# A change to a kernel

A Trainium2 kernel in raw Bass. Each change is traced through the code before it is run; then its result is given, and at the end why.

## The inputs

From the reference program:

~~~python
kernel_name = 'mk_macaron_d1_jaxref_r8_023bc1'
_drawn_inputs = setup_inputs
def setup_inputs(seed: int=0):
    np.random.seed(seed)
    _w = jnp.asarray
    def _L0_attn_setup():
        import jax, jax.numpy as jnp
        import numpy as np
        KEY_DIM = 16
        key = jax.random.key(seed)
        k1, k2, k3, k4, k5 = jax.random.split(key, 5)
        B, N, D, H, KD, VD = (2, 256, 128, 16, 16, 64)
        return {'x': jax.random.normal(k1, (B, N, D), dtype=jnp.float32), 'query_proj': jax.random.normal(k2, (H, KD, D), dtype=jnp.float32) * 0.02, 'key_proj': jax.random.normal(k3, (H, KD, D), dtype=jnp.float32) * 0.02, 'value_proj': jax.random.normal(k4, (H, VD, D), dtype=jnp.float32) * 0.02, 'output_proj': jax.random.normal(k5, (D, H, VD), dtype=jnp.float32) * 0.02}
    _L0_attn_in = _L0_attn_setup()
    def _L0_ffn_setup():
        import jax, jax.numpy as jnp
        import numpy as np
        NS, L, H = (8, 256, 128)
        M, E, K = (512, 8, 2)
        EPS = 1e-09
        key = jax.random.key(seed)
        ks = jax.random.split(key, 5)
        s = 0.02
        return {'x': jax.random.normal(ks[0], (NS, L, H), jnp.float32), 'Wr': jax.random.normal(ks[1], (H, E), jnp.float32) * s, 'br': jnp.zeros((E,), jnp.float32), 'W1': jax.random.normal(ks[2], (E, H, M), jnp.float32) * s, 'b1': jnp.zeros((E, M), jnp.float32), 'W2': jax.random.normal(ks[3], (E, M, H), jnp.float32) * s, 'b2': jnp.zeros((E, H), jnp.float32)}
    _L0_ffn_in = _L0_ffn_setup()
    _d = {'L0_attn_x': _L0_attn_in['x'], 'L0_attn_query_proj': _L0_attn_in['query_proj'], 'L0_attn_key_proj': _L0_attn_in['key_proj'], 'L0_attn_value_proj': _L0_attn_in['value_proj'], 'L0_attn_output_proj': _L0_attn_in['output_proj'], 'L0_ffn_Wr': _L0_ffn_in['Wr'], 'L0_ffn_br': _L0_ffn_in['br'], 'L0_ffn_W1': _L0_ffn_in['W1'], 'L0_ffn_b1': _L0_ffn_in['b1'], 'L0_ffn_W2': _L0_ffn_in['W2'], 'L0_ffn_b2': _L0_ffn_in['b2']}
    _x0 = _d['L0_attn_x']
    _d['L0_attn_x'] = jax.random.normal(jax.random.fold_in(jax.random.key(seed), 1), (2, 1024, 128), dtype=_x0.dtype)
    del _x0
    return _d
def setup_inputs(seed=0):
    import zlib
    import numpy as np
    out = dict(_drawn_inputs(seed))
    spreads = {'L0_ffn_br': (0.0, 0.1), 'L0_ffn_b1': (0.0, 0.469), 'L0_ffn_b2': (0.0, 0.1)}
    factors = {'L0_attn_query_proj': 8.0,
     'L0_attn_key_proj': 8.0,
     'L0_attn_value_proj': 8.0,
     'L0_attn_output_proj': 8.0}
    for name, (base, spread) in spreads.items():
        noise = np.random.default_rng([zlib.crc32(name.encode()), seed]).standard_normal(out[name].shape)
        drawn = base * np.exp(spread * noise) if base else spread * noise
        out[name] = jnp.asarray(drawn.astype(out[name].dtype))
    for name, factor in factors.items():
        out[name] = (out[name] * factor).astype(out[name].dtype)
    return out
~~~

## The kernel

This version passes the check below.

~~~python
import concourse.bass as bass
from concourse import mybir
from contextlib import ExitStack
F32 = mybir.dt.float32
F32R = mybir.dt.float32r
ALU = mybir.AluOpType
ACT = mybir.ActivationFunctionType
AX = mybir.AxisListType
P = 128
D = 128
B, N = 2, 1024
TOK = B * N
NT = TOK // P
GR = TOK // 512
TPG = NT // GR
E, M = 8, 512
MC = M // P
H, KD, VD = 16, 16, 64
MT = N // P
NP = H // 2
PAIRS = B * NP
STEPS = PAIRS * MT
ERING, VRING, SLOTS = 8, 4, 3
LEAD = 5
LN_EPS = 1e-5
EPS = 1e-9
SCALE = float(KD) ** -0.5
C_ID, C_PRI = 0, P
C_W = P + E
def macaron_kernel(nc, x, cst, wqk, wv, wo, wr, br, w1, b1, w2, b2, out):
    ctx = ExitStack()
    with ctx:
        def sem(name):
            return ctx.enter_context(nc.semaphore(name))
        def sb(name, shape, dt, stack=ctx):
            return stack.enter_context(nc.sbuf_tensor(name, shape, dt))
        ps = ctx.enter_context(nc.psum_tensor("ps", [P, 8 * 512], F32))
        def bank(b, n=1):
            return ps[:, b * 512:(b + n) * 512]
        xt = sb("xt", [P, NT, D], F32)
        xhi = sb("xhi", [P, TOK], F32R)
        xlo = sb("xlo", [P, TOK], F32R)
        xn = sb("xn", [P, 2, TPG, D], F32)
        consts = sb("consts", [P, C_W], F32)
        ident = consts[:, C_ID:C_ID + P]
        priority = consts[:, C_PRI:C_PRI + E]
        stats = sb("stats", [P, NT, 6], F32)
        mv = sb("mv", [P, NT, 2], F32)
        rstd = sb("rstd", [P, NT], F32)
        mark = sb("mark", [P, 8], F32)
        mhalf = sb("mhalf", [P, TPG], F32)
        wr_sb = sb("wr_sb", [P, E], F32)
        br_sb = sb("br_sb", [P, E], F32)
        b1_sb = sb("b1_sb", [P, 2, MC], F32)
        b2_sb = sb("b2_sb", [P, E], F32)
        w1raw = sb("w1raw", [P, 2, M], F32)
        w2raw = sb("w2raw", [P, 2, MC * D], F32)
        w1hi = sb("w1hi", [P, 2, M], F32R)
        w1lo = sb("w1lo", [P, 2, M], F32R)
        w2hi = sb("w2hi", [P, 2, MC * D], F32R)
        w2lo = sb("w2lo", [P, 2, MC * D], F32R)
        ffn = ExitStack()
        gb = sb("gb", [P, 2, TOK], F32, ffn)
        hf = sb("hf", [P, MC, 512], F32, ffn)
        hhi = sb("hhi", [P, 2, MC, 512], F32R, ffn)
        xf = sb("xf", [P, TOK], F32, ffn)
        hlo = sb("hlo", [P, 2, MC, 512], F32R, ffn)
        ysc = sb("ysc", [P, 2, 512], F32, ffn)
        pr = sb("pr", [P, NT, E], F32, ffn)
        gw = sb("gw", [P, NT, E], F32, ffn)
        pick = sb("pick", [P, 2, NT, E], F32, ffn)
        rest = sb("rest", [P, NT, E], F32, ffn)
        rcol = sb("rcol", [P, NT], F32, ffn)
        col = sb("col", [P, NT], F32, ffn)
        gte = sb("gte", [P, E, NT], F32, ffn)
        gT = sb("gT", [P, P], F32, ffn)
        acc = sb("acc", [P, TOK], F32, ffn)
        ffn.close()
        att = ExitStack()
        oT1 = ExitStack()
        oT_b1 = sb("oT_b1", [P, NP, N], F32, oT1)
        oT1.close()
        V = sb("V", [P, NT, H * VD], F32, att)
        oT_b0 = sb("oT_b0", [P, NP, N], F32, att)
        oT = (oT_b0, oT_b1)
        qs = sb("qs", [P, 2, N], F32R, att)
        ks = sb("ks", [P, 2, N], F32R, att)
        wo_sb = sb("wo_sb", [P, NP, D], F32, att)
        vs = sb("vs", [P, VRING, 2 * VD], F32, att)
        nmax = sb("nmax", [P, ERING], F32, att)
        esum = sb("esum", [P, ERING], F32, att)
        rsum = sb("rsum", [P, 2 * VRING], F32, att)
        early = ExitStack()
        sthi = sb("sthi", [P, 4, 512], F32R, early)
        stlo = sb("stlo", [P, 4, 512], F32R, early)
        wqkraw = sb("wqkraw", [P, 4 * P], F32, early)
        wqkhi = sb("wqkhi", [P, 4 * P], F32R, early)
        wqklo = sb("wqklo", [P, 4 * P], F32R, early)
        wvraw = sb("wvraw", [P, H * VD], F32, early)
        wvhi = sb("wvhi", [P, H * VD], F32R, early)
        wvlo = sb("wvlo", [P, H * VD], F32R, early)
        early.close()
        ef = sb("ef", [P, ERING, N], F32, att)
        att.close()
        qkd = nc.dram_tensor("qk_parts", [2, H, 2, KD, TOK], F32, kind="Internal").ap()
        gd = [nc.dram_tensor(f"gates{f}", [P, P], F32, kind="Internal").ap() for f in range(2)]
        x_v = x.rearrange("b n d -> (b n) d").rearrange("(g t p) d -> g p t d", g=GR, p=P)
        out_v = out.rearrange("b n d -> (b n) d").rearrange("(g t p) d -> g p t d", g=GR, p=P)
        s_x = [sem(f"s_x{g}") for g in range(GR)]
        s_cst = sem("s_cst")
        s_fill = sem("s_fill")
        s_out = sem("s_out")
        class Norm:
            def __init__(self, k, src):
                self.k, self.src = k, src
                self.back = sem(f"n{k}_back")
                self.res = sem(f"n{k}_res")
                self.st = sem(f"n{k}_st")
                self.mv = sem(f"n{k}_mv")
                self.eps = sem(f"n{k}_eps")
                self.rstd = sem(f"n{k}_rstd")
                self.xn = sem(f"n{k}_xn")
                self.fwd = sem(f"n{k}_fwd")
                self.x32 = sem(f"n{k}_x32")
                self.hi = sem(f"n{k}_hi")
                self.lo = sem(f"n{k}_lo")
        norms = [Norm(0, None), Norm(1, acc), Norm(2, None), Norm(3, acc)]
        def back_bank(n, g):
            return g if n.k == 2 else (4, 5, 0, 1)[g]
        def back_pe(pe, n, g):
            for t in range(TPG):
                at = (g * TPG + t) * P
                last = nc.tensor.transpose(bank(back_bank(n, g))[:, t * P:(t + 1) * P], n.src[:, at:at + P], ident)
            last.then_inc(n.back, 1)
        def residual_dve(dve, n, g):
            dve.wait_ge(n.back, g - 1 if n.k == 2 else g + 1)
            xg = xt[:, g * TPG:(g + 1) * TPG, :]
            nc.vector.tensor_tensor(xg, xg, bank(back_bank(n, g)).rearrange("p (t d) -> p t d", d=D),
                                    ALU.add).then_inc(n.res, 1)
        def forward_pe(pe, n, g):
            pe.wait_ge(n.xn, g + 1)
            if g >= 2:
                pe.wait_ge(n.lo, g - 1)
            for t in range(TPG):
                last = nc.tensor.transpose(bank(6 + g % 2)[:, t * P:(t + 1) * P], xn[:, g % 2, t, :], ident)
            last.then_inc(n.fwd, 1)
        def norm_pe(pe, n, F):
            for g in range(GR + 1):
                if g < GR:
                    forward_pe(pe, n, g)
                if g > 0:
                    logits_pe(pe, F, g - 1)
        def high_act(act, n, g):
            cols = slice(g * 512, (g + 1) * 512)
            act.wait_ge(n.fwd, g + 1)
            if n.k != 1:
                nc.scalar.activation(xf[:, cols], bank(6 + g % 2), ACT.Copy).then_inc(n.x32, 1)
            nc.scalar.activation(xhi[:, cols], bank(6 + g % 2), ACT.Copy).then_inc(n.hi, 1)
        def norm_act(act, n):
            for g in range(GR):
                high_act(act, n, g)
        def norm_pool(pool, n):
            for g in range(GR):
                r = rstd[:, g * TPG:(g + 1) * TPG]
                pool.wait_ge(n.mv, g + 1)
                nc.gpsimd.tensor_scalar(r, mv[:, g * TPG:(g + 1) * TPG, 1], LN_EPS, None, ALU.add).then_inc(n.eps, 1)
                pool.wait_ge(n.eps, g + 1)
                nc.gpsimd.tensor_tensor(r, r, mhalf[:, :], ALU.pow).then_inc(n.rstd, 1)
        def statistics_dve(dve, n, g):
            if n.k == 0:
                dve.wait_ge(s_x[g], 16)
            elif n.k == 2 and g < 2:
                dve.wait_ge(s_res, TPG * (g + 1))
            else:
                residual_dve(dve, n, g)
                dve.wait_ge(n.res, g - 1 if n.k == 2 else g + 1)
            for t in range(g * TPG, (g + 1) * TPG):
                last = nc.vector.bn_stats(stats[:, t, :], xt[:, t, :])
            last.then_inc(n.st, 1)
            dve.wait_ge(n.st, g + 1)
            for t in range(g * TPG, (g + 1) * TPG):
                last = nc.vector.bn_aggr(mv[:, t, :], stats[:, t, :])
            last.then_inc(n.mv, 1)
        def scaled_dve(dve, n, g):
            dve.wait_ge(n.rstd, g + 1)
            if g >= 2:
                dve.wait_ge(n.fwd, g - 1)
            for t in range(TPG):
                a = g * TPG + t
                last = nc.vector.tensor_scalar(xn[:, g % 2, t, :], xt[:, a, :], mv[:, a, 0:1], rstd[:, a:a + 1],
                                               ALU.subtract, ALU.mult)
            last.then_inc(n.xn, 1)
        def low_dve(dve, n, g):
            cols = slice(g * 512, (g + 1) * 512)
            dve.wait_ge(n.hi, g + 1)
            nc.vector.tensor_tensor(xlo[:, cols], bank(6 + g % 2), xhi[:, cols].bitcast(F32),
                                    ALU.subtract).then_inc(n.lo, 1)
        def norm_dve(dve, n):
            done = 2 if n.k == 2 else 0
            for g in range(done, GR + 2):
                if g < GR:
                    statistics_dve(dve, n, g)
                if done <= g - 1 < GR:
                    scaled_dve(dve, n, g - 1)
                if g >= 2:
                    low_dve(dve, n, g - 2)
        class Ffn:
            def __init__(self, f, n, after):
                self.f, self.n, self.after = f, n, after
                self.logit = sem(f"f{f}_logit")
                self.sh = sem(f"f{f}_sh")
                self.ex = sem(f"f{f}_ex")
                self.lg = sem(f"f{f}_lg")
                self.chain = sem(f"f{f}_chain")
                self.g = sem(f"f{f}_g")
                self.gT = sem(f"f{f}_gT")
                self.gTs = sem(f"f{f}_gTs")
                self.gd = sem(f"f{f}_gd")
                self.acc0 = sem(f"f{f}_acc0")
                self.whi = sem(f"f{f}_whi")
                self.wready = sem(f"f{f}_wready")
                self.h = sem(f"f{f}_h")
                self.gelu = sem(f"f{f}_gelu")
                self.hi = sem(f"f{f}_hi")
                self.lo = sem(f"f{f}_lo")
                self.y = sem(f"f{f}_y")
                self.scaled = sem(f"f{f}_scaled")
                self.acc = sem(f"f{f}_acc")
                self.w = [sem(f"f{f}_w{u}") for u in range(2)]
                self.gb = [sem(f"f{f}_gb{u}") for u in range(2)]
                self.b1 = [sem(f"f{f}_b1{u}") for u in range(2)]
        ffns = [Ffn(0, norms[0], norms[1]), Ffn(1, norms[2], norms[3])]
        Y0 = A0 = 2
        S0 = L0 = 4
        SKEW = 3
        def load_expert(q, F, e, u):
            q.dma_start(w1raw[:, u, :], w1[bass.ds(e, 1), :, :].rearrange("a p n -> (a p) n")).then_inc(F.w[u], 16)
            q.dma_start(w2raw[:, u, :], w2[bass.ds(e, 1), :, :].rearrange("a p n -> (a p) n")).then_inc(F.w[u], 16)
        def load_gates(q, F, e, u):
            src = gd[F.f].rearrange("a b -> (a b)").rearrange("(e n) -> e n", e=E)[bass.ds(e, 1), :]
            q.dma_start(gb[:, u, :], src.broadcast_to([P, TOK])).then_inc(F.gb[u], 16)
        def load_bias(q, F, e, u):
            q.dma_start(b1_sb[:, u, :], b1[bass.ds(e, 1), :, :].rearrange("a p n -> (a p) n")).then_inc(F.b1[u], 16)
        def first_weights_sync(sp, F):
            for e in range(2):
                load_expert(sp, F, e, e)
                load_bias(sp, F, e, e)
        def first_weights_act(act, F):
            act.wait_ge(F.w[0], 32)
            high_weights(F, 0)
        def first_weights_pool(pool, F):
            pool.wait_ge(F.whi, 1)
            low_weights(F, 0)
        def high_weights(F, u):
            nc.scalar.activation(w1hi[:, u, :], w1raw[:, u, :], ACT.Copy)
            nc.scalar.activation(w2hi[:, u, :], w2raw[:, u, :], ACT.Copy).then_inc(F.whi, 1)
        def low_weights(F, u):
            nc.gpsimd.tensor_tensor(w1lo[:, u, :], w1raw[:, u, :], w1hi[:, u, :].bitcast(F32), ALU.subtract)
            nc.gpsimd.tensor_tensor(w2lo[:, u, :], w2raw[:, u, :], w2hi[:, u, :].bitcast(F32),
                                    ALU.subtract).then_inc(F.wready, 1)
        def ffn_sync(sp, F):
            sp.wait_ge(F.gTs, 1)
            sp.dma_start(gd[F.f], gT[:, :]).then_inc(F.gd, 16)
            sp.wait_ge(F.gd, 16)
            for e in range(2):
                load_gates(sp, F, e, e)
            with sp.Fori(0, E // 2 - 1) as i:
                for u in range(2):
                    sp.wait_ge(F.wready, i * 2 + (u + 1))
                    load_expert(sp, F, i * 2 + (u + 2), u)
                for u in range(2):
                    sp.wait_ge(F.gelu, i * 32 + 16 * (u + 1))
                    load_bias(sp, F, i * 2 + (u + 2), u)
                    sp.wait_ge(F.scaled, i * 8 + (S0 + 4 * (u + 1)))
                    load_gates(sp, F, i * 2 + (u + 2), u)
        def ffn_units(eng, body):
            body(0, True, False)
            with eng.Fori(1, E // 2 - 1) as i:
                body(i, False, False)
            body(E // 2 - 1, False, True)
        def next_expert(i, s):
            return s % GR == 0 and not (isinstance(i, int) and i == E // 2 - 1 and s >= GR)
        def logits_pe(pe, F, g):
            pe.wait_ge(F.n.x32, g + 1)
            for t in range(g * TPG, (g + 1) * TPG):
                last = nc.tensor.matmul(bank(5)[:, t * E:(t + 1) * E], xf[:, t * P:(t + 1) * P], wr_sb[:, :],
                                        start=True, stop=True)
            last.then_inc(F.logit, 1)
        def ffn_pe(pe, F):
            pe.wait_ge(F.n.lo, GR)
            def hidden(i, s, mc):
                u, tt = (s // GR) % 2, s % GR
                if tt == 0 and mc == 0:
                    pe.wait_ge(F.wready, i * 2 + (s // GR + 1))
                if not (isinstance(i, int) and i == 0 and s == 0):
                    pe.wait_ge(F.gelu, i * 32 + (4 * s + mc - 3))
                w = slice(mc * P, (mc + 1) * P)
                cols = slice(tt * 512, (tt + 1) * 512)
                nc.tensor.matmul(bank(mc), w1lo[:, u, w], xhi[:, cols], start=True, stop=False)
                nc.tensor.matmul(bank(mc), w1hi[:, u, w], xlo[:, cols], start=False, stop=False)
                nc.tensor.matmul(bank(mc), w1hi[:, u, w], xhi[:, cols], start=False, stop=True).then_inc(F.h, 1)
            def output(i, s, mc):
                u, tt = s // GR, s % GR
                if mc == 0:
                    pe.wait_ge(F.scaled, i * 8 + (s + S0 - 3))
                pe.wait_ge(F.lo, i * 32 + (4 * s + mc + 1 + L0))
                w = slice(mc * D, (mc + 1) * D)
                y = bank(4 + s % 4)
                nc.tensor.matmul(y, w2lo[:, u, w], hhi[:, s % 2, mc, :], start=(mc == 0), stop=False)
                nc.tensor.matmul(y, w2hi[:, u, w], hlo[:, s % 2, mc, :], start=False, stop=False)
                last = nc.tensor.matmul(y, w2hi[:, u, w], hhi[:, s % 2, mc, :], start=False, stop=(mc == MC - 1))
                if mc == MC - 1:
                    last.then_inc(F.y, 1)
            for mc in range(MC):
                hidden(0, 0, mc)
            def body(i, first, last):
                for s in range(2 * GR):
                    if first and s == 2:
                        pe.wait_ge(F.g, 1)
                        nc.tensor.transpose(bank(7)[:, 0:P], gte[:, :, :].rearrange("p e t -> p (e t)"),
                                            ident).then_inc(F.gT, 1)
                    for mc in range(MC):
                        if not (last and s == 2 * GR - 1):
                            hidden(i, s + 1, mc)
                        if first and s == 3 and mc == 0:
                            pe.wait_ge(F.gTs, 1)
                        output(i, s, mc)
            ffn_units(pe, body)
            pe.wait_ge(F.gelu, GR * E * MC)
            for g in range(GR):
                pe.wait_ge(F.acc, A0 + GR * (E - 1) + g + 1)
                back_pe(pe, F.after, g)
        def ffn_act(act, F):
            act.wait_ge(F.sh, 1)
            nc.scalar.activation(pr[:, :, :], pr[:, :, :], ACT.Exp).then_inc(F.ex, 1)
            def front(i, s):
                u = s // GR % 2
                if s % GR == 0:
                    act.wait_ge(F.b1[u], i * 16 + (s // (2 * GR) + 1) * 16)
                for mc in range(MC):
                    act.wait_ge(F.h, i * 32 + (4 * s + mc + 1))
                    act.wait_ge(F.lo, i * 32 + (4 * s + mc + 1))
                    nc.scalar.activation(hf[:, mc, :], bank(mc), ACT.Gelu,
                                         bias=b1_sb[:, u, mc:mc + 1]).then_inc(F.gelu, 1)
            def back(i, s):
                if next_expert(i, s):
                    u = (s // GR + 1) % 2
                    e = i * 2 + s // GR
                    act.wait_ge(F.y, e * 4 + Y0)
                    act.wait_ge(F.w[u], (i + (s // GR + 1) // 2) * 32 + 32)
                    high_weights(F, u)
            def body(i, first, last):
                for s in range(2 * GR):
                    if not (last and s == 2 * GR - 1):
                        front(i, s + 1)
                    back(i, s)
            front(0, 0)
            ffn_units(act, body)
        def ffn_pool(pool, F):
            nc.gpsimd.memset(acc[:, :], 0.0).then_inc(F.acc0, 1)
            if F.f == 0:
                first_weights_pool(pool, F)
                att_weights_pool(pool)
            def body(i, first, last):
                for s in range(2 * GR):
                    tt = s % GR
                    pool.wait_ge(F.scaled, i * 8 + (s + 1 + S0))
                    a = acc[:, tt * 512:(tt + 1) * 512]
                    nc.gpsimd.tensor_tensor(a, a, ysc[:, s % 2, :], ALU.add).then_inc(F.acc, 1)
                    if tt == GR - 2 and not last:
                        pool.wait_ge(F.whi, i * 2 + (s // GR + 3))
                        low_weights(F, s // GR)
            pool.wait_ge(F.whi, 2)
            low_weights(F, 1)
            pool.wait_ge(F.acc0, 1)
            ffn_units(pool, body)
        def ffn_dve(dve, F):
            dve.wait_ge(F.logit, GR)
            nc.vector.tensor_tensor(pr[:, :, :], bank(5)[:, 0:NT * E].rearrange("p (t e) -> p t e", e=E),
                                    br_sb[:, :].unsqueeze(1).broadcast_to([P, NT, E]), ALU.add).then_inc(F.lg, 1)
            dve.wait_ge(F.lg, 1)
            nc.vector.tensor_reduce(col[:, :], pr[:, :, :], AX.X, ALU.max).then_inc(F.lg, 1)
            dve.wait_ge(F.lg, 2)
            nc.vector.tensor_tensor(pr[:, :, :], pr[:, :, :], col[:, :].unsqueeze(2).broadcast_to([P, NT, E]),
                                    ALU.subtract).then_inc(F.sh, 1)
            nc.vector.memset(mark[:, 0 + 4 * F.f:1 + 4 * F.f], 0.0).then_inc(F.scaled, S0)
            nc.vector.memset(mark[:, 1 + 4 * F.f:2 + 4 * F.f], 0.0).then_inc(F.acc, A0)
            nc.vector.memset(mark[:, 2 + 4 * F.f:3 + 4 * F.f], 0.0).then_inc(F.y, Y0)
            nc.vector.memset(mark[:, 3 + 4 * F.f:4 + 4 * F.f], 0.0).then_inc(F.lo, L0)
            def router():
                count = [0]
                def link(ins):
                    count[0] += 1
                    ins.then_inc(F.chain, 1)
                def linked():
                    dve.wait_ge(F.chain, count[0])
                def over(t):
                    return t.unsqueeze(2).broadcast_to([P, NT, E])
                dve.wait_ge(F.ex, 1)
                link(nc.vector.tensor_reduce(col[:, :], pr[:, :, :], AX.X, ALU.add))
                yield
                linked()
                link(nc.vector.reciprocal(rcol[:, :], col[:, :]))
                yield
                linked()
                link(nc.vector.tensor_tensor(pr[:, :, :], pr[:, :, :], over(rcol[:, :]), ALU.mult))
                for k in range(2):
                    src = (pr, rest)[k]
                    one = pick[:, k, :, :]
                    yield
                    linked()
                    link(nc.vector.tensor_reduce(col[:, :], src[:, :, :], AX.X, ALU.max))
                    yield
                    linked()
                    link(nc.vector.tensor_tensor(one, src[:, :, :], over(col[:, :]), ALU.is_equal))
                    yield
                    linked()
                    link(nc.vector.tensor_tensor(gw[:, :, :], one, priority.unsqueeze(1).broadcast_to([P, NT, E]),
                                                 ALU.mult))
                    yield
                    linked()
                    link(nc.vector.tensor_reduce(col[:, :], gw[:, :, :], AX.X, ALU.max))
                    yield
                    linked()
                    link(nc.vector.tensor_tensor(one, gw[:, :, :], over(col[:, :]), ALU.is_equal))
                    if k == 0:
                        yield
                        linked()
                        link(nc.vector.scalar_tensor_tensor(rest[:, :, :], one, -2.0, pr[:, :, :], ALU.mult, ALU.add))
                yield
                linked()
                link(nc.vector.tensor_tensor(gw[:, :, :], pick[:, 0, :, :], pick[:, 1, :, :], ALU.add))
                yield
                linked()
                link(nc.vector.tensor_tensor(gw[:, :, :], gw[:, :, :], pr[:, :, :], ALU.mult))
                for last in range(2):
                    yield
                    linked()
                    link(nc.vector.tensor_reduce(col[:, :], gw[:, :, :], AX.X, ALU.add))
                    yield
                    linked()
                    link(nc.vector.tensor_scalar(col[:, :], col[:, :], EPS, None, ALU.add))
                    yield
                    linked()
                    link(nc.vector.reciprocal(rcol[:, :], col[:, :]))
                    yield
                    linked()
                    if not last:
                        link(nc.vector.tensor_tensor(gw[:, :, :], gw[:, :, :], over(rcol[:, :]), ALU.mult))
                nc.vector.scalar_tensor_tensor(gte[:, :, :].rearrange("p e t -> p t e"), gw[:, :, :], 0.5,
                                               over(rcol[:, :]), ALU.mult, ALU.mult).then_inc(F.g, 1)
            def front(i, s, gates=iter(())):
                dve.wait_ge(F.y, i * 8 + (s + Y0 - 1))
                for mc in range(MC):
                    dve.wait_ge(F.gelu, i * 32 + (4 * s + mc + 1))
                    nc.vector.tensor_copy(hhi[:, s % 2, mc, :], hf[:, mc, :]).then_inc(F.hi, 1)
                    next(gates, None)
                    dve.wait_ge(F.hi, i * 32 + (4 * s + mc + 1))
                    nc.vector.tensor_tensor(hlo[:, s % 2, mc, :], hf[:, mc, :], hhi[:, s % 2, mc, :].bitcast(F32),
                                            ALU.subtract).then_inc(F.lo, 1)
                    next(gates, None)
            def back(i, s):
                u, tt = s // GR, s % GR
                if tt == 0:
                    dve.wait_ge(F.gb[u], i * 16 + 16)
                dve.wait_ge(F.y, i * 8 + (s + 1 + Y0))
                dve.wait_ge(F.acc, i * 8 + (s + A0 - 1))
                nc.vector.scalar_tensor_tensor(ysc[:, s % 2, :], bank(4 + s % 4), b2_sb[:, bass.ds(i * 2 + u, 1)],
                                               gb[:, u, tt * 512:(tt + 1) * 512], ALU.add,
                                               ALU.mult).then_inc(F.scaled, 1)
            def body(i, first, last):
                for s in range(2 * GR):
                    if not (last and s + SKEW >= 2 * GR):
                        front(i, s + SKEW)
                    back(i, s)
            gates = router()
            for _ in range(3):
                next(gates)
            for s in range(SKEW):
                front(0, s, gates)
            for _ in gates:
                pass
            dve.wait_ge(F.gT, 1)
            nc.vector.tensor_copy(gT[:, :], bank(7)[:, 0:P]).then_inc(F.gTs, 1)
            ffn_units(dve, body)
        s_wv = sem("s_wv")
        s_wqk = sem("s_wqk")
        s_whi = sem("s_whi")
        s_wlo = sem("s_wlo")
        s_qk = sem("s_qk")
        s_qkhi = sem("s_qkhi")
        s_qklo = sem("s_qklo")
        s_st = [sem(f"s_st{u}") for u in range(4)]
        s_v = sem("s_v")
        s_va = sem("s_va")
        s_wo = sem("s_wo")
        s_pair = [sem(f"s_pair{u}") for u in range(2)]
        s_s = sem("s_s")
        s_max = sem("s_max")
        s_exp = sem("s_exp")
        s_rs = sem("s_rs")
        s_vs = sem("s_vs")
        s_av = [sem(f"s_av{half}") for half in range(2)]
        s_o = [sem(f"s_o{half}") for half in range(2)]
        s_op = sem("s_op")
        s_res = sem("s_res")
        V_BANKS = (4, 5, 0, 1)
        UNITS = [(what, hg, g) for g in range(GR) for what in range(2) for hg in range(2)]
        PAIR_DMAS = 6
        HEADS = 2 * STEPS
        def slot_bank(u):
            return 2 * (u % SLOTS)
        def first_step(k):
            return k * MT
        def last_step(k):
            return k * MT + MT - 1
        def att_weights_sync(sp):
            sp.dma_start(wqkraw[:, :], wqk).then_inc(s_wqk, 16)
            sp.dma_start(wvraw[:, :], wv).then_inc(s_wv, 16)
            sp.dma_start(wo_sb[:, :, :], wo.rearrange("(p hh) v d -> (hh v) p d", hh=2)).then_inc(s_wo, 16)
        def att_weights_act(act):
            act.wait_ge(s_wqk, 16)
            nc.scalar.activation(wqkhi[:, :], wqkraw[:, :], ACT.Copy).then_inc(s_whi, 1)
            act.wait_ge(s_wv, 16)
            nc.scalar.activation(wvhi[:, :], wvraw[:, :], ACT.Copy).then_inc(s_whi, 1)
        def att_weights_pool(pool):
            pool.wait_ge(s_whi, 1)
            nc.gpsimd.tensor_tensor(wqklo[:, :], wqkraw[:, :], wqkhi[:, :].bitcast(F32), ALU.subtract).then_inc(s_wlo, 1)
            pool.wait_ge(s_whi, 2)
            nc.gpsimd.tensor_tensor(wvlo[:, :], wvraw[:, :], wvhi[:, :].bitcast(F32), ALU.subtract).then_inc(s_wlo, 1)
        def att_sync(sp):
            def load_pair(k):
                b, p = divmod(k, NP)
                u = k % 2
                cols = slice(b * N, (b + 1) * N)
                for hh in range(2):
                    for part in range(2):
                        rows = slice(hh * 64 + 2 * part * KD, hh * 64 + 2 * (part + 1) * KD)
                        src = qkd[0, 2 * p + hh:2 * p + hh + 1, part, :, cols].broadcast_to([2, KD, N])
                        sp.dma_start(qs[rows, u, :].bitcast(F32), src).then_inc(s_pair[u], 16)
                    rows = slice(hh * 64, hh * 64 + 64)
                    src = qkd[1, 2 * p + hh, :, :, cols].rearrange("c k n -> (c k) n")
                    src = src.unsqueeze(0).broadcast_to([2, 2 * KD, N])
                    sp.dma_start(ks[rows, u, :].bitcast(F32), src).then_inc(s_pair[u], 16)
            def stage(n):
                what, hg, g = UNITS[n]
                sp.wait_ge(s_qklo, n + 1)
                rows = slice(hg * 8, hg * 8 + 8)
                for part, st in enumerate((sthi, stlo)):
                    dst = qkd[what, rows, part, :, g * 512:(g + 1) * 512]
                    sp.dma_start(dst, st[:, n % 4, :].bitcast(F32)).then_inc(s_st[n % 4], 16)
            early_units = len(UNITS) * 3 // 4
            for n in range(early_units):
                stage(n)
            for u in range(4):
                sp.wait_ge(s_st[u], 32 * len(UNITS) // B // 4)
            load_pair(0)
            for n in range(early_units, len(UNITS)):
                stage(n)
            load_pair(1)
            for u in range(4):
                sp.wait_ge(s_st[u], 32 * len(UNITS) // 4)
            for k in range(2, PAIRS):
                sp.wait_ge(s_s, 2 * first_step(k - 1))
                load_pair(k)
        def att_pe(pe):
            n = norms[1]
            for g in range(2):
                forward_pe(pe, n, g)
            pe.wait_ge(s_wlo, 2)
            def values(unit):
                t, half = divmod(unit, 2)
                if unit == 2:
                    pe.wait_ge(n.res, GR)
                if unit >= 4:
                    pe.wait_ge(s_va, unit - 3)
                w = slice(half * 512, (half + 1) * 512)
                cols = slice(t * P, (t + 1) * P)
                o = bank(V_BANKS[unit % 4])
                nc.tensor.matmul(o, xlo[:, cols], wvhi[:, w], start=True, stop=False)
                nc.tensor.matmul(o, xhi[:, cols], wvlo[:, w], start=False, stop=False)
                nc.tensor.matmul(o, xhi[:, cols], wvhi[:, w], start=False, stop=True).then_inc(s_v, 1)
            for u, (what, hg, g) in enumerate(UNITS):
                if what == 0 and hg == 0:
                    pe.wait_ge(n.lo, g + 1)
                if u >= 2:
                    pe.wait_ge(s_qklo, u - 1)
                cols = slice(g * 512, (g + 1) * 512)
                w = slice((what * 2 + hg) * P, (what * 2 + hg + 1) * P)
                o = bank(2 + u % 2)
                nc.tensor.matmul(o, wqklo[:, w], xhi[:, cols], start=True, stop=False)
                nc.tensor.matmul(o, wqkhi[:, w], xlo[:, cols], start=False, stop=False)
                nc.tensor.matmul(o, wqkhi[:, w], xhi[:, cols], start=False, stop=True).then_inc(s_qk, 1)
                values(u)
                if u % 4 == 1 and g < 2:
                    forward_pe(pe, n, g + 2)
            for unit in range(len(UNITS), 2 * NT):
                values(unit)
            pe.wait_ge(s_va, 2 * NT)
            pe.wait_ge(s_qklo, len(UNITS))
            pe.wait_ge(s_wo, 16)
            def scores(u):
                if u >= HEADS:
                    return
                t, x = divmod(u, 2)
                k, m = divmod(t, MT)
                if m == 0 and x == 0:
                    pe.wait_ge(s_pair[k % 2], 16 * PAIR_DMAS * (k // 2 + 1))
                if u >= SLOTS:
                    pe.wait_ge(s_exp, u - SLOTS + 1)
                rows = slice(x * 64, (x + 1) * 64)
                for half in range(2):
                    last = nc.tensor.matmul(bank(slot_bank(u) + half), ks[rows, k % 2, m * P:(m + 1) * P],
                                            qs[rows, k % 2, half * 512:(half + 1) * 512], start=True, stop=True)
                last.then_inc(s_s, 1)
            def products(t, half):
                k, m = divmod(t, MT)
                pe.wait_ge(s_exp, 2 * t + 2)
                pe.wait_ge(s_vs, t + 1)
                if m == 0 and k > 0:
                    pe.wait_ge(s_o[half], k)
                if half == 1 and m == 0 and k >= NP:
                    pe.wait_ge(s_res, k - NP + 1)
                for x in range(2):
                    last = nc.tensor.matmul(bank(6 + half)[x * VD:(x + 1) * VD, :], vs[:, t % VRING, x * VD:(x + 1) * VD],
                                            ef[:, (2 * t + x) % ERING, half * 512:(half + 1) * 512],
                                            start=(m == 0), stop=(m == MT - 1))
                last.then_inc(s_av[half], 1)
            def outproj(b, j, o):
                for p in range(NP):
                    last = nc.tensor.matmul(o, oT[b][:, p, j * P:(j + 1) * P], wo_sb[:, p, :],
                                            start=(p == 0), stop=(p == NP - 1))
                return last
            for u in range(LEAD):
                scores(u)
            for t in range(STEPS):
                scores(2 * t + LEAD)
                products(t, 0)
                k, m = divmod(t, MT)
                if m == 0 and k >= NP:
                    pe.wait_ge(s_o[0], k)
                    pe.wait_ge(s_o[1], k)
                    outproj(0, k - NP, bank(7)[:, 0:D]).then_inc(s_op, 1)
                scores(2 * t + LEAD + 1)
                products(t, 1)
            for g in range(2, GR):
                pe.wait_ge(s_o[g - 2], PAIRS)
                for tt in range(TPG):
                    last = outproj(1, (g - 2) * TPG + tt, bank(back_bank(norms[2], g))[:, tt * D:(tt + 1) * D])
                last.then_inc(norms[2].back, 1)
        def att_act(act):
            for g in range(2):
                high_act(act, norms[1], g)
            def values(unit):
                t, half = divmod(unit, 2)
                act.wait_ge(s_v, unit + 1)
                nc.scalar.activation(V[:, t, half * 512:(half + 1) * 512], bank(V_BANKS[unit % 4]),
                                     ACT.Copy).then_inc(s_va, 1)
            for n, (what, hg, g) in enumerate(UNITS):
                act.wait_ge(s_qk, n + 1)
                if n >= 4:
                    act.wait_ge(s_st[n % 4], 32 * (n // 4))
                nc.scalar.activation(sthi[:, n % 4, :], bank(2 + n % 2), ACT.Copy,
                                     scale=(SCALE, 1.0)[what]).then_inc(s_qkhi, 1)
                values(n)
                if n % 4 == 1 and g < 2:
                    high_act(act, norms[1], g + 2)
            for unit in range(len(UNITS), 2 * NT):
                values(unit)
            def exps(u):
                c = u % ERING
                act.wait_ge(s_max, u + 1)
                if u >= ERING:
                    act.wait_ge(s_av[1], (u - ERING) // 2 + 1)
                nc.scalar.activation(ef[:, c, :], bank(slot_bank(u), 2), ACT.Exp, bias=nmax[:, c:c + 1],
                                     accum_out=esum[:, c:c + 1]).then_inc(s_exp, 1)
            def second_half(k):
                b, p = divmod(k, NP)
                act.wait_ge(s_av[1], last_step(k) + 1)
                nc.scalar.activation(oT[b][:, p, 512:1024], bank(7), ACT.Copy).then_inc(s_o[1], 1)
            for u in range(4):
                act.wait_ge(s_st[u], 32 * len(UNITS) // 4)
            for u in range(HEADS):
                exps(u)
                for k in range(PAIRS - 1):
                    if u == 2 * last_step(k) + 5:
                        second_half(k)
            second_half(PAIRS - 1)
        def att_dve(dve):
            n = norms[1]
            statistics_dve(dve, n, 0)
            statistics_dve(dve, n, 1)
            scaled_dve(dve, n, 0)
            statistics_dve(dve, n, 2)
            scaled_dve(dve, n, 1)
            low_dve(dve, n, 0)
            statistics_dve(dve, n, 3)
            low_dve(dve, n, 1)
            scaled_dve(dve, n, 2)
            for u, (what, hg, g) in enumerate(UNITS):
                dve.wait_ge(s_qkhi, u + 1)
                nc.vector.scalar_tensor_tensor(stlo[:, u % 4, :], bank(2 + u % 2), (SCALE, 1.0)[what],
                                               sthi[:, u % 4, :].bitcast(F32), ALU.mult,
                                               ALU.subtract).then_inc(s_qklo, 1)
                if u == 1:
                    scaled_dve(dve, n, 3)
                if u % 4 == 2 and g < 2:
                    low_dve(dve, n, g + 2)
            def maxima(u):
                c = u % ERING
                dve.wait_ge(s_s, u + 1)
                nc.vector.tensor_reduce(nmax[:, c:c + 1], bank(slot_bank(u), 2), AX.X, ALU.max,
                                        negate=True).then_inc(s_max, 1)
            def inverses(t):
                c, r = 2 * t % ERING, 2 * (t % VRING)
                dve.wait_ge(s_exp, 2 * t + 2)
                nc.vector.reciprocal(rsum[:, r:r + 2], esum[:, c:c + 2]).then_inc(s_rs, 1)
            def first_half(k):
                b, p = divmod(k, NP)
                dve.wait_ge(s_av[0], last_step(k) + 1)
                nc.vector.tensor_copy(oT[b][:, p, 0:512], bank(6)).then_inc(s_o[0], 1)
            def residual(j):
                dve.wait_ge(s_op, j + 1)
                nc.vector.tensor_tensor(xt[:, j, :], xt[:, j, :], bank(7)[:, 0:D], ALU.add).then_inc(s_res, 1)
            for u in range(HEADS):
                maxima(u)
                if u % 2 == 1 and u >= 3:
                    inverses((u - 3) // 2)
                for k in range(PAIRS - 1):
                    if u == 2 * last_step(k) + 5:
                        first_half(k)
                    if k >= NP - 1 and u == 2 * first_step(k + 1) + 6:
                        residual(k - NP + 1)
            inverses(STEPS - 1)
            for g in range(2):
                statistics_dve(dve, norms[2], g)
            first_half(PAIRS - 1)
            for g in range(2):
                scaled_dve(dve, norms[2], g)
        def att_pool(pool):
            for t in range(STEPS):
                k, m = divmod(t, MT)
                b, p = divmod(k, NP)
                r = 2 * (t % VRING)
                pool.wait_ge(s_rs, t + 1)
                if t >= VRING:
                    pool.wait_ge(s_av[1], t - VRING + 1)
                nc.gpsimd.tensor_tensor(vs[:, t % VRING, :].rearrange("q (h v) -> q h v", h=2),
                                        V[:, b * MT + m, p * 2 * VD:(p + 1) * 2 * VD].rearrange("q (h v) -> q h v", h=2),
                                        rsum[:, r:r + 2].unsqueeze(2).broadcast_to([P, 2, VD]),
                                        ALU.mult).then_inc(s_vs, 1)
        block = ctx.enter_context(nc.Block())
        @block.sync
        def _(sp):
            sp.dma_start(xt[:, 0:TPG, :], x_v[0]).then_inc(s_x[0], 16)
            sp.dma_start(consts[:, :], cst).then_inc(s_cst, 16)
            for g in range(1, GR):
                sp.dma_start(xt[:, g * TPG:(g + 1) * TPG, :], x_v[g]).then_inc(s_x[g], 16)
            sp.dma_start(wr_sb[:, :], wr).then_inc(s_cst, 16)
            sp.dma_start(br_sb[:, :], br.unsqueeze(0).broadcast_to([P, E])).then_inc(s_cst, 16)
            sp.dma_start(b2_sb[:, :], b2).then_inc(s_cst, 16)
            first_weights_sync(sp, ffns[0])
            att_weights_sync(sp)
            ffn_sync(sp, ffns[0])
            att_sync(sp)
            first_weights_sync(sp, ffns[1])
            ffn_sync(sp, ffns[1])
            for g in range(GR):
                sp.wait_ge(norms[3].res, g + 1)
                sp.dma_start(out_v[g], xt[:, g * TPG:(g + 1) * TPG, :]).then_inc(s_out, 16)
            sp.wait_ge(s_out, 16 * GR)
            for F in ffns:
                sp.wait_ge(F.gd, 16)
        @block.gpsimd
        def _(pool):
            nc.gpsimd.memset(mhalf[:, :], -0.5).then_inc(s_fill, 1)
            pool.wait_ge(s_fill, 1)
            norm_pool(pool, norms[0])
            ffn_pool(pool, ffns[0])
            norm_pool(pool, norms[1])
            att_pool(pool)
            first_weights_pool(pool, ffns[1])
            norm_pool(pool, norms[2])
            ffn_pool(pool, ffns[1])
        @block.scalar
        def _(act):
            act.wait_ge(s_cst, 64)
            first_weights_act(act, ffns[0])
            norm_act(act, norms[0])
            att_weights_act(act)
            ffn_act(act, ffns[0])
            att_act(act)
            first_weights_act(act, ffns[1])
            norm_act(act, norms[2])
            ffn_act(act, ffns[1])
        @block.vector
        def _(dve):
            dve.wait_ge(s_cst, 64)
            norm_dve(dve, norms[0])
            ffn_dve(dve, ffns[0])
            att_dve(dve)
            norm_dve(dve, norms[2])
            ffn_dve(dve, ffns[1])
            for g in range(GR):
                residual_dve(dve, norms[3], g)
        @block.tensor
        def _(pe):
            pe.wait_ge(s_cst, 64)
            norm_pe(pe, norms[0], ffns[0])
            ffn_pe(pe, ffns[0])
            att_pe(pe)
            norm_pe(pe, norms[2], ffns[1])
            ffn_pe(pe, ffns[1])
def kernel(L0_attn_x, L0_attn_query_proj, L0_attn_key_proj, L0_attn_value_proj, L0_attn_output_proj,
           L0_ffn_Wr, L0_ffn_br, L0_ffn_W1, L0_ffn_b1, L0_ffn_W2, L0_ffn_b2):
    import numpy as np
    import concourse.bacc as bacc
    from concourse.bass_utils import run_bass_kernel_spmd
    query = np.asarray(L0_attn_query_proj).reshape(KD, H, D).transpose(1, 0, 2)
    key = np.asarray(L0_attn_key_proj)
    consts = np.zeros((P, C_W), np.float32)
    consts[:, C_ID:C_ID + P] = np.eye(P)
    consts[:, C_PRI:] = E - np.arange(E)
    arrays = {
        "x": L0_attn_x,
        "cst": consts,
        "wqk": np.concatenate([query.reshape(H * KD, D), key.reshape(H * KD, D)]).T,
        "wv": np.asarray(L0_attn_value_proj).reshape(H * VD, D).T,
        "wo": np.asarray(L0_attn_output_proj).transpose(1, 2, 0),
        "wr": L0_ffn_Wr,
        "br": L0_ffn_br,
        "w1": L0_ffn_W1,
        "b1": np.asarray(L0_ffn_b1).reshape(E, MC, P).transpose(0, 2, 1),
        "w2": np.asarray(L0_ffn_W2).reshape(E, MC, P, D).transpose(0, 2, 1, 3).reshape(E, P, MC * D),
        "b2": np.asarray(L0_ffn_b2).T,
    }
    nc = bacc.Bacc("TRN2", target_bir_lowering=False, num_devices=1)
    feed, args = {}, []
    for name, a in arrays.items():
        a = np.ascontiguousarray(a)
        feed[f"in_{name}"] = a
        args.append(nc.dram_tensor(f"in_{name}", a.shape, F32, kind="ExternalInput").ap())
    args.append(nc.dram_tensor("out_0", (B, N, D), F32, kind="ExternalOutput").ap())
    macaron_kernel(nc, *args)
    return run_bass_kernel_spmd(nc, [feed], core_ids=[0]).results[0]["out_0"]
~~~

## The check

Each version is built for the chip and then run in the instruction-level simulator with its race detector on. The run must end, and the outputs must be finite and agree with the reference within bounds. A version can fail by a data race, a semaphore race, a deadlock, NaN or inf, wrong values, a read of memory that it has not written, or a refusal by the build. The simulator fills memory that was never written with NaN and refuses most reads of bytes that still belong to an earlier tile.

## Change 1, to the kernel above

~~~diff
--- before.py
+++ after.py
@@ -607,7 +607,7 @@
                 if m == 0 and x == 0:
                     pe.wait_ge(s_pair[k % 2], 16 * PAIR_DMAS * (k // 2 + 1))
                 if u >= SLOTS:
-                    pe.wait_ge(s_exp, u - SLOTS + 1)
+                    pe.wait_ge(s_max, u - SLOTS + 1)
                 rows = slice(x * 64, (x + 1) * 64)
                 for half in range(2):
                     last = nc.tensor.matmul(bank(slot_bank(u) + half), ks[rows, k % 2, m * P:(m + 1) * P],
@@ -635,13 +635,13 @@
                 scores(u)
             for t in range(STEPS):
                 scores(2 * t + LEAD)
+                scores(2 * t + LEAD + 1)
                 products(t, 0)
                 k, m = divmod(t, MT)
                 if m == 0 and k >= NP:
                     pe.wait_ge(s_o[0], k)
                     pe.wait_ge(s_o[1], k)
                     outproj(0, k - NP, bank(7)[:, 0:D]).then_inc(s_op, 1)
-                scores(2 * t + LEAD + 1)
                 products(t, 1)
             for g in range(2, GR):
                 pe.wait_ge(s_o[g - 2], PAIRS)
@@ -670,16 +670,12 @@
             def exps(u):
                 c = u % ERING
                 act.wait_ge(s_max, u + 1)
-                if u >= ERING:
-                    act.wait_ge(s_av[1], (u - ERING) // 2 + 1)
-                nc.scalar.activation(ef[:, c, :], bank(slot_bank(u), 2), ACT.Exp, bias=nmax[:, c:c + 1],
+                nc.scalar.activation(ef[:, c, :], ef[:, c, :], ACT.Exp, scale=-1.0, bias=nmax[:, c:c + 1],
                                      accum_out=esum[:, c:c + 1]).then_inc(s_exp, 1)
             def second_half(k):
                 b, p = divmod(k, NP)
                 act.wait_ge(s_av[1], last_step(k) + 1)
                 nc.scalar.activation(oT[b][:, p, 512:1024], bank(7), ACT.Copy).then_inc(s_o[1], 1)
-            for u in range(4):
-                act.wait_ge(s_st[u], 32 * len(UNITS) // 4)
             for u in range(HEADS):
                 exps(u)
                 for k in range(PAIRS - 1):
@@ -709,8 +705,10 @@
             def maxima(u):
                 c = u % ERING
                 dve.wait_ge(s_s, u + 1)
-                nc.vector.tensor_reduce(nmax[:, c:c + 1], bank(slot_bank(u), 2), AX.X, ALU.max,
-                                        negate=True).then_inc(s_max, 1)
+                if u >= ERING:
+                    dve.wait_ge(s_av[1], (u - ERING) // 2 + 1)
+                nc.vector.tensor_scalar(ef[:, c, :], bank(slot_bank(u), 2), -1.0, None, ALU.mult, ALU.min,
+                                        accum_out=nmax[:, c:c + 1]).then_inc(s_max, 1)
             def inverses(t):
                 c, r = 2 * t % ERING, 2 * (t % VRING)
                 dve.wait_ge(s_exp, 2 * t + 2)
@@ -722,6 +720,8 @@
             def residual(j):
                 dve.wait_ge(s_op, j + 1)
                 nc.vector.tensor_tensor(xt[:, j, :], xt[:, j, :], bank(7)[:, 0:D], ALU.add).then_inc(s_res, 1)
+            for u in range(4):
+                dve.wait_ge(s_st[u], 32 * len(UNITS) // 4)
             for u in range(HEADS):
                 maxima(u)
                 if u % 2 == 1 and u >= 3:
~~~

### Trace

1. The hunks in order.
   - `scores(u)`: the slot-reuse wait becomes `pe.wait_ge(s_max, u - SLOTS + 1)` (PSUM banks 0-5).
   - PE step loop: `scores(2 * t + LEAD + 1)` moves ahead of `products(t, 0)` and the outproj.
   - `exps(u)`: loses its `s_av[1]` wait. It reads `ef[:, c, :]` in place of the banks, with `scale=-1.0`.
   - ACT loses the four `s_st` waits.
   - `maxima(u)`: gains the `s_av[1]` wait. `tensor_reduce` becomes `tensor_scalar` from two banks into `ef`, with `accum_out=nmax`.
   - DVE gains the four `s_st` waits ahead of `maxima(0)`.

2. Arithmetic. DVE writes ef = -S. With `ALU.min` as the accumulation, nmax = min(-S) = -max S. ACT computes exp(-1·ef + nmax) = exp(S - max S), as before, and sums it into `esum`. If the accumulator were also seeded with 0, nmax would be min(0, -max S). That is a shift shared by numerator and sum, so it cancels in `rsum` unless the exponentials underflow. The values hold.

3. Operand legality. The DVE input is one PSUM tensor of 1024 fp32 over two banks, as the old reduce read. The output is fp32 SBUF, and counts match at 1024. The immediate is -1.0 and the accumulator output is `[P,1]` fp32. The Trainium skill's "DVE: scalar operands, raw-bit mode, write accounting and state across instructions" puts the type refusal for accumulator reads on int32, and these are fp32. ACT reads and writes the same `ef` pattern with a `[P,1]` bias. The skill does not say whether the builder takes `None` with `ALU.min` here, so a small doubt remains.

4. Can PE overwrite a slot still being read? The only reader of banks 0-5 is now `maxima`. Score 3 reuses slot 0 and waits `s_max` >= 1, so `maxima(0)` is done. Score 100 waits 98, covering `maxima(97)`, same slot 1. Score 255 waits 253, covering 252. No ACT read of these banks remains in the loop. Before score 0, `s_va` >= 32 and `s_qklo` >= 16 close the earlier readers.

5. Can `maxima(u)` overwrite `ef` in use? At u = 8 it waits `s_av[1]` >= 1. That increment follows both halves of products(0), which waited `s_exp` >= 2. At u = 9 the value is again 1, correct for step 0. At u = 255 it is 247//2+1 = 124, covering step 123, which used heads 246 and 247. The PE completes matmuls in program order, so half 0 is covered too.

6. `nmax[c]`: exps(u-8) read it before `s_exp`, which those products waited for. `esum[c]`: the reciprocal gives `s_rs`, the pool gives `s_vs`, then products, `s_av[1]`, `maxima(u)` and `s_max` precede the new `exps(u)`. ACT's lost `s_av` wait is inherited through `s_max`. PE reads `ef` only after `s_exp` >= 2t+2, so never the raw -S.

7. First use of `ef`. It is 32 KiB laid over `early`: sthi and stlo 16, wqk tensors 6, then wv tensors. The staging DMAs read sthi and stlo: 4 units per slot × 32 = 128, and DVE waits 32*16//4 = 128 before any write. Weight readers on PE finish before `s_s` reaches 1; pool and ACT weight work precedes `s_wlo` >= 2. ACT's first `ef` write follows `s_max` >= 1. The removed ACT waits leave nothing open.

8. Deadlock at the start? Scores 0-4 need at most `s_max` >= 2; scores 5 and 6 need 3 and 4. Maxima 0-3 have no `s_av` wait. The `s_st` waits need 16 `s_qklo`, all issued earlier on DVE. This start runs.

9. General t: `scores(2t+6)` needs `maxima(2t+3)`, whose `s_av` target is t-2, while t has been produced. `inverses(t)` follows that maxima, and products(t) comes later on PE. No cycle.

10. Pair edge, L = last_step(k). DVE stops in `first_half(k)` after `maxima(2L+5)` and `inverses(L+1)`. PE's scores 2L+7 and 2L+8 need `s_max` 2L+5 and 2L+6, both reached. Products(L,0) needs only `inverses(L)`. ACT's `second_half(k)` after exps(2L+5) needs products(L,1), also free.

11. Residual edge: `residual` comes after `maxima(2L+8)`, needing score 2L+8, now issued before products(L+1,0), and `s_av[1]` >= L+1. Outproj gives `s_op`, residual gives `s_res`, then products(L+1,1) proceeds. For k = 7, L = 63: score 134, `s_av[1]` 64, `s_res` 1. This closes.

12. Tail: scores at 256 and above return. Outproj into banks 2 and 3 follows products(127), `s_exp` 256, hence `s_max` 256, covering `maxima(253)`. The `load_pair` waits still mean that all scores of pair k-2 finished.

13. Weighing: no fault was found. The riskiest new access is DVE's write of `ef` over a ring entry, closed by `dve.wait_ge(s_av[1], (u - ERING) // 2 + 1)` and, for the first lap, by the moved `s_st` waits. The remaining doubt is the accumulating `tensor_scalar` form. The forecast is a pass.

Verdict before the run: it passes the check (chance of passing: 86 in 100).

### Result

The version passed the check. It also gave the right result on a Trainium2 chip.

## Why change 1 passed

A near version failed with a data race:

~~~text
RaceCondition: Single-core race (core 0)
WRITE(ef) without proper synchronization with prior op READ(sthi) that updates s_st0 to 112, but this WRITE only waited on s_st0 >= 96. The prior op is SDMA packets on HWDGE queue of SP (qSPDynamicHW) engines 0,1,2,3,4,5,6,7 (#74 on engine 0).
Prior Instruction I-186 :  SP DMACopy wait:S[s_qklo]>=13 out=[dt.float32@qk_parts_set+1536:[[65536, 8], [2048, 16], [1, 512]]] in=[dt.float32@sthi_set:[[2048, 128], [1, 1], [1, 512]]] queue=qSPDynamicHW mode=Copy oob_is_err=True cce_op=AluOpType.bypass single_packet=False ant_dge_precooked=False  update:S[s_st0]+=16
[cut]
~~~

From that version to this one:

~~~diff
--- before.py
+++ after.py
@@ -677,6 +677,4 @@
                 act.wait_ge(s_av[1], last_step(k) + 1)
                 nc.scalar.activation(oT[b][:, p, 512:1024], bank(7), ACT.Copy).then_inc(s_o[1], 1)
-            for u in range(4):
-                act.wait_ge(s_st[u], 32 * len(UNITS) // 4)
             for u in range(HEADS):
                 exps(u)
@@ -723,4 +721,6 @@
                 dve.wait_ge(s_op, j + 1)
                 nc.vector.tensor_tensor(xt[:, j, :], xt[:, j, :], bank(7)[:, 0:D], ALU.add).then_inc(s_res, 1)
+            for u in range(4):
+                dve.wait_ge(s_st[u], 32 * len(UNITS) // 4)
             for u in range(HEADS):
                 maxima(u)
~~~

The easiest place to break was the first lap of the `ef` ring. `ef` lies over `sthi` and `stlo`, and this change gives its first write to DVE instead of ACT. The staging DMAs may still be reading those tensors. DVE now runs `dve.wait_ge(s_st[u], 32 * len(UNITS) // 4)`, which is 128 on each of the four semaphores: 4 units × 2 DMAs × 16.

The near version kept that loop on ACT, behind which DVE's write does not stand. The message names the DMA that waits `s_qklo` >= 13, which is unit 12 reading `sthi`, and it raises `s_st0` to 112. DVE knew only 96. Likely that came through ACT's `act.wait_ge(s_st[n % 4], 32 * (n // 4))` at n = 12, passed on by `s_qkhi`. In the kernel before the change ACT wrote `ef` first, behind its own loop.

The rule, from the message and code: the compute engine that first writes reused bytes must be ordered behind the completion of the DMAs reading them, which in this kernel their full counts show. The DMA skill page agrees that only the full count shows completion.

Later laps are held by `dve.wait_ge(s_av[1], (u - ERING) // 2 + 1)`. ACT is ordered through `s_max`, and PSUM slots through `pe.wait_ge(s_max, u - SLOTS + 1)`.

The trace in hindsight. The forecast was right. Step 7 decided it: it placed `ef` over the staging tensors, counted 128 per semaphore and named the moved waits; the near version's race confirms that those waits are needed before DVE's write. Steps 4, 5, 10 and 11 recount correctly: 253 covers head 252, 124 covers step 123, and `maxima(134)` needs `s_av[1]` at 64.

The pass settles step 3's doubt about the accumulating `tensor_scalar` with `None` and `ALU.min`: it builds, and the result is right in the simulator and on the chip. Whether the accumulator is seeded, step 2's aside, stays open.

To carry over. When a change hands the first write of an overlaid buffer to another compute engine, check that the new writer itself is ordered behind the completion of every DMA still reading the old bytes (shown in this kernel by their full semaphore counts), and not merely behind an earlier count passed on by another engine.
